# A change to a kernel

A Trainium2 kernel in raw Bass. Each change is traced through the code before it is run; then its result is given, and at the end why.

## The inputs

From the reference program:

~~~python
kernel_name = 'mk_flamingo_gated_d1_seqx_r4_8085e8'
~~~

The reference program's inputs, by name, type and shape:

~~~text
x: float32 [32, 100, 512]
ctx_1024: float32 [32, 361, 256]
g_xattn: float32 [1]
g_ffn: float32 [1]
L0_xattn_Wq: float32 [512, 2048]
L0_xattn_Wk: float32 [256, 2048]
L0_xattn_Wv: float32 [256, 2048]
L0_xattn_Wo: float32 [2048, 512]
L0_xattn_gq: float32 [128]
L0_xattn_gk: float32 [128]
L0_ffn_w_gate: float32 [2048, 512]
L0_ffn_w_up: float32 [2048, 512]
L0_ffn_w_down: float32 [512, 2048]
~~~

## The kernel

This version passes the check below. Parts that the changes do not touch are left out, as marked.

~~~python
import concourse.bass as bass
from concourse import mybir
from contextlib import ExitStack
F32 = mybir.dt.float32
BF16 = mybir.dt.bfloat16
ALU = mybir.AluOpType
ACT = mybir.ActivationFunctionType
AX_X = mybir.AxisListType.X
EPS = 1e-5
ROUND = 1.5 * 2.0 ** 23
QMAX = 127.0
def started(value):
    return not isinstance(value, int) or value > 0
def product(pe, out, w_hi, w_lo, m_hi, m_lo, first, last):
    pe.matmul(out, w_hi, m_hi, start=first, stop=False)
    pe.matmul(out, w_hi, m_lo, start=False, stop=False)
    return pe.matmul(out, w_lo, m_hi, start=False, stop=last)
def attention_block(nc, x, ctx, g_xattn, wq, wk, wv, wo, gq, gk, x1):
    B, SQ, DM = x.shape
    _, SK, DC = ctx.shape
    D = gq.shape[0]
    INNER = wq.shape[1]
    H = INNER // D
    P = 128
    PAIRS = B // 2
    QT = 2 * SQ
    G = 4
    NG = H // G
    UNITS = 2 * NG
    CM = DM // P
    CC = DC // P
    KVT = -(-SK // P)
    KV = [min(P, SK - t * P) for t in range(KVT)]
    SKP = SK + SK % 2
    NT = DM // P
# ... lines 36 to 55 left out
    AT_FIRST = {k: n for n, k in enumerate(first_uses)}
    AT_LOOP = {k: n for n, k in enumerate(shared_uses(True))}
    AT_LAST = {k: n for n, k in enumerate(shared_uses(False))}
    USES = len(AT_LOOP)
    assert USES % 2 == 0
    def use(i, key):
        if isinstance(i, int) and i < 0:
            return AT_FIRST[key], AT_FIRST[key] % 2
        last = isinstance(i, int) and i == PAIRS - 1
        k = (AT_LAST if last else AT_LOOP)[key] + len(first_uses)
        return i * USES + k, k % 2
    def more_queries(u, last_pair):
        return u // 2 + 1 < NG or not last_pair
    def prob_turn(i, u, h):
        last = isinstance(i, int) and i == PAIRS - 1 and u == UNITS - 1
        return i * (2 * G * UNITS) + (2 * G * (u + 1) + h) - (G if last else 0)
    def key_turn(i, u, h):
        first = isinstance(i, int) and i < 0 and u == UNITS
        return i * (2 * G * UNITS) + (2 * G * u - G + h) + (G if first else 0)
    with ExitStack() as stack:
        def sb(name, shape, dt):
            return stack.enter_context(nc.sbuf_tensor(name, shape, dt))
        def sem(name):
            return stack.enter_context(nc.semaphore(name))
# ... lines 80 to 96 left out
        prob = sb("prob", [SQ, 2, G, KVT * P], F32)
# ... lines 98 to 112 left out
        def bank(name):
            return stack.enter_context(nc.psum_tensor(name, [P, 512], F32))
# ... lines 115 to 132 left out
        turned, turn_hi, turn_lo = sem("turned"), sem("turn_hi"), sem("turn_lo")
        scored, nmax_done, nbias_done = sem("scored"), sem("nmax_done"), sem("nbias_done")
        exp_done, rden_done, prob_done = sem("exp_done"), sem("rden_done"), sem("prob_done")
# ... lines 136 to 143 left out
        PER = INNER // DM
        for h in range(0, H, PER):
            pieces.append((wo_heads[:, h:h + PER, :], wo_hi[:, h:h + PER, :], wo_lo[:, h:h + PER, :]))
        def staged(n, like):
            s = stage[:, n % 2, :]
            return s if len(like.shape) == 2 else s.rearrange("p (h n) -> p h n", h=PER)
# ... lines 150 to 155 left out
            def load_ctx(j, b):
                row = (j * 2 + b) * SK
                full = (KVT - 1) * P
                sp.dma_start(ctx_raw[:, b, 0:KVT - 1, :],
                             ctx_rows[bass.ds(row, full), :].rearrange("(t p) d -> p t d", p=P)
                             ).then_inc(ctx_in[b], 16)
                sp.dma_start(ctx_raw[0:KV[-1], b, KVT - 1, :],
                             ctx_rows[bass.ds(row + full, KV[-1]), :]).then_inc(ctx_in[b], 16)
            def load_x(j, b, dst, s):
                sp.dma_start(dst[:, b, :], x_rows[bass.ds((j * 2 + b) * SQ, SQ), :]).then_inc(s[b], 16)
            def store(i, b):
                sp.wait_ge(shared_free, use(i, ("yt", b))[0] + 1)
                sp.dma_start(x1[bass.ds((i * 2 + b) * SQ, SQ), :], xres[:, b, :]).then_inc(x1_out[b], 16)
# ... lines 169 to 196 left out
        def _(eng):
            pe = nc.tensor
            def keys(i, u, t):
                v = u % UNITS
                hg, b, n = v // 2, v % 2, i * (UNITS * KVT) + (KVT * u + t)
                if UNITS <= u < UNITS + 2 and t == 0:
                    eng.wait_ge(shared_free, use(i, ("ctx", b, CC - 1))[0] + 1)
                if started(n - 1):
                    eng.wait_ge(khat_done, n - 1)
                out = keys_ps[(KVT * u + t) % 2][0:KV[t], :]
                for c in range(CC):
                    cols = slice(t * P, t * P + KV[t])
                    last = product(pe, out, ctxT_hi[:, b, c, cols], ctxT_lo[:, b, c, cols],
                                   wk_hi[:, c, hg * 512:(hg + 1) * 512], wk_lo[:, c, hg * 512:(hg + 1) * 512],
                                   c == 0, c == CC - 1)
                last.then_inc(keys_done, 1)
            def turn_keys(i, u, h):
                n = key_turn(i, u, h)
                if h == 0:
                    eng.wait_ge(khat_done, i * (UNITS * KVT) + KVT * (u + 1))
                if started(n - 1):
                    eng.wait_ge(turn_lo, n - 1)
                for t in range(KVT):
                    last = pe.transpose(turn_ps[h % 2][:, t * P:t * P + KV[t]],
                                        khat[0:KV[t], u % 2, t, h * D:(h + 1) * D], ident[0:KV[t], 0:KV[t]])
                last.then_inc(turned, 1)
            def scores(i, u, h):
                b = u % 2
                eng.wait_ge(turn_lo, key_turn(i, u, h) + 1)
                if h >= 2:
                    eng.wait_ge(exp_done, i * (UNITS * G) + (G * u + h - 1))
                qs = slice(b * SQ, (b + 1) * SQ)
                product(pe, score_ps[h % 2][0:SQ, 0:SK], qT_hi[:, h, qs], qT_lo[:, h, qs],
                        kT_hi[:, h, 0:SK], kT_lo[:, h, 0:SK], True, True).then_inc(scored, 1)
            def turn_probs(i, u, h):
                eng.wait_ge(prob_done, i * (UNITS * G) + (G * u + h + 1))
                eng.wait_ge(turn_lo, prob_turn(i, u, h) - 1)
                for t in range(KVT):
                    last = pe.transpose(turn_ps[h % 2][:, t * SQ:(t + 1) * SQ],
                                        prob[:, u % 2, h, t * P:(t + 1) * P], ident[0:SQ, 0:SQ])
                last.then_inc(turned, 1)
            def mixed(i, u, c):
                b = u % 2
                if c == 0:
                    eng.wait_ge(nat_ready, (i * 2 + b + 1) * KVT)
                    eng.wait_ge(turn_lo, prob_turn(i, u, G - 1) + 1)
                n, k = use(i, ("u", u, c))
                if started(n - 1):
                    eng.wait_ge(shared_free, n - 1)
                for t in range(KVT):
                    cols, rows = slice(c * P, (c + 1) * P), slice(0, KV[t])
                    last = product(pe, shared_ps[k][:, 0:G * SQ], nat_hi[rows, b, t, cols], nat_lo[rows, b, t, cols],
                                   pT_hi[rows, t, :], pT_lo[rows, t, :], t == 0, t == KVT - 1)
                last.then_inc(shared_done, 1)
            def turn_ctx(i, b):
                for c in range(CC):
                    n, k = use(i, ("ctx", b, c))
                    if c == 0:
                        eng.wait_ge(ctx_in[b], (i + 2) * 32)
                    if started(n - 1):
                        eng.wait_ge(shared_free, n - 1)
                    for t in range(KVT):
                        last = pe.transpose(shared_ps[k][:, t * P:t * P + KV[t]],
                                            ctx_raw[0:KV[t], b, t, c * P:(c + 1) * P], ident[0:KV[t], 0:KV[t]])
                    last.then_inc(shared_done, 1)
            def turn_x(i, b):
                n, k = use(i, ("x", b))
                eng.wait_ge(xhat_ready, (i + 1) * 2 + b + 1)
                if started(n - 1):
                    eng.wait_ge(shared_free, n - 1)
                for c in range(CM):
                    last = pe.transpose(shared_ps[k][:, c * SQ:(c + 1) * SQ],
                                        xin[:, b, c * P:(c + 1) * P], ident[0:SQ, 0:SQ])
                last.then_inc(shared_done, 1)
            def queries(i, hg, h):
                n, k = use(i, ("q", hg, h))
                if hg == NG and h == 0:
                    eng.wait_ge(shared_free, use(i, ("x", 1))[0] + 1)
                if started(n - 1):
                    eng.wait_ge(shared_free, n - 1)
                cols = slice((hg % NG * G + h) * D, (hg % NG * G + h + 1) * D)
                for c in range(CM):
                    last = product(pe, shared_ps[k][:, 0:QT], wq_hi[:, c, cols], wq_lo[:, c, cols],
                                   xT_hi[:, c, :], xT_lo[:, c, :], c == 0, c == CM - 1)
                last.then_inc(shared_done, 1)
            def query_squares(i, hg):
                n, k = use(i, ("qss", hg))
                eng.wait_ge(q_sq_done, (i * NG + hg + 1) * G)
                eng.wait_ge(shared_free, n - 1)
                for b in range(2):
                    for h in range(G):
                        last = pe.matmul(shared_ps[k][0:SQ, b * G + h:b * G + h + 1],
                                         qsq[:, h, b * SQ:(b + 1) * SQ], ones[:, 0:1], start=True, stop=True)
                last.then_inc(shared_done, 1)
            def heads_out(i, hg, h):
                n, k = use(i, ("o", hg, h))
                if h == 0:
                    eng.wait_ge(shared_free, use(i, ("u", 2 * hg + 1, CC - 1))[0] + 1)
                if started(n - 1):
                    eng.wait_ge(shared_free, n - 1)
                cols = slice((hg * G + h) * D, (hg * G + h + 1) * D)
                for c in range(CC):
                    last = product(pe, shared_ps[k][:, 0:QT], wv_hi[:, c, cols], wv_lo[:, c, cols],
                                   uT_hi[:, c, h, :], uT_lo[:, c, h, :], c == 0, c == CC - 1)
                last.then_inc(shared_done, 1)
            def project(i):
                for m in range(NT):
                    n, k = use(i, ("y", m))
                    if started(n - 1):
                        eng.wait_ge(shared_free, n - 1)
                    for h in range(H):
                        if m == 0 and h == H - 1:
                            eng.wait_ge(shared_free, use(i, ("o", NG - 1, G - 1))[0] + 1)
                        last = product(pe, shared_ps[k][:, 0:QT], wo_hi[:, h, m * P:(m + 1) * P],
                                       wo_lo[:, h, m * P:(m + 1) * P], oT_hi[:, h, :], oT_lo[:, h, :],
                                       h == 0, h == H - 1)
                    last.then_inc(shared_done, 1)
                for b in range(2):
                    n, k = use(i, ("yt", b))
                    eng.wait_ge(shared_free, use(i, ("y", NT - 1))[0] + 1)
                    if started(n - 1):
                        eng.wait_ge(shared_free, n - 1)
                    for m in range(NT):
                        last = pe.transpose(shared_ps[k][0:SQ, m * P:(m + 1) * P],
                                            yT[:, m, b * SQ:(b + 1) * SQ], ident[:, :])
                    last.then_inc(shared_done, 1)
            def side(i, u, h, last_pair):
                if u % 2 == 1:
                    heads_out(i, u // 2, h)
                elif more_queries(u, last_pair):
                    queries(i, u // 2 + 1, h)
            def pair(i, last_pair):
                for u in range(UNITS):
                    ahead1, ahead2, ahead3 = (u + k < UNITS or not last_pair for k in (1, 2, 3))
                    if ahead1:
                        scores(i, u + 1, 0), scores(i, u + 1, 1)
                    mixed(i, u, 0), mixed(i, u, 1)
                    if ahead2:
                        turn_keys(i, u + 2, 0), turn_keys(i, u + 2, 1)
                    if ahead1:
                        scores(i, u + 1, 2), scores(i, u + 1, 3)
                    if ahead3:
                        keys(i, u + 3, 0)
                    side(i, u, 0, last_pair)
                    if ahead2:
                        turn_keys(i, u + 2, 2), turn_keys(i, u + 2, 3)
                    if ahead3:
                        keys(i, u + 3, 1)
                    side(i, u, 1, last_pair)
                    if ahead1:
                        turn_probs(i, u + 1, 0), turn_probs(i, u + 1, 1)
                    if ahead3:
                        keys(i, u + 3, 2)
                    side(i, u, 2, last_pair), side(i, u, 3, last_pair)
                    if ahead1:
                        turn_probs(i, u + 1, 2), turn_probs(i, u + 1, 3)
                    if u % 2 == 0 and more_queries(u, last_pair):
                        query_squares(i, u // 2 + 1)
                    if not last_pair and u in (UNITS - 5, UNITS - 4):
                        turn_ctx(i, u - (UNITS - 5))
                    if not last_pair and u == UNITS - 3:
                        turn_x(i, 0), turn_x(i, 1)
                project(i)
            eng.wait_ge(consts_ready, 4)
            turn_ctx(-1, 0), turn_ctx(-1, 1), turn_x(-1, 0), turn_x(-1, 1)
            eng.wait_ge(w_lo_done, len(pieces))
            for u in range(UNITS, UNITS + 3):
                for t in range(KVT):
                    keys(-1, u, t)
                if u == UNITS:
                    for h in range(G):
                        queries(-1, NG, h)
                    query_squares(-1, NG)
                if u == UNITS + 1:
                    for h in range(G):
                        turn_keys(-1, UNITS, h)
            for h in range(G):
                scores(-1, UNITS, h)
            for h in range(G):
                turn_keys(-1, UNITS + 1, h)
            for h in range(G):
                turn_probs(-1, UNITS, h)
            with eng.Fori(0, PAIRS - 1) as i:
                pair(i, False)
            pair(PAIRS - 1, True)
        @block.scalar
        def _(eng):
            act = nc.scalar
            def copy(out, in_):
                return act.activation(out, in_, ACT.Copy)
            def square_keys(i, u, t):
                n = i * (UNITS * KVT) + (KVT * u + t)
                k = (KVT * u + t) % 2
                eng.wait_ge(keys_done, n + 1)
                act.activation(ksq[0:KV[t], k, :], keys_ps[k][0:KV[t], :], ACT.Square).then_inc(ksq_done, 1)
            def turn_keys_hi(i, u, h):
                eng.wait_ge(turned, key_turn(i, u, h) + 1)
                copy(kT_hi[:, h, 0:SK], turn_ps[h % 2][:, 0:SK]).then_inc(turn_hi, 1)
            def turn_probs_hi(i, u, h):
                eng.wait_ge(turned, prob_turn(i, u, h) + 1)
                copy(pT_hi[:, :, h * SQ:(h + 1) * SQ],
                     turn_ps[h % 2][:, 0:KVT * SQ].rearrange("p (t q) -> p t q", t=KVT)).then_inc(turn_hi, 1)
            def softmax_exp(i, u, h):
                v = u % UNITS
                col, r = G * v + h, (v % 2) * G + h
                eng.wait_ge(nbias_done, i * (UNITS * G) + (G * u + h + 1))
                act.activation(prob[:, v % 2, h, 0:SK], score_ps[h % 2][0:SQ, 0:SK], ACT.Exp,
                               bias=nbias[:, col:col + 1], scale=qrs[:, v // 2 % 2, r:r + 1],
                               accum_out=den[:, col:col + 1]).then_inc(exp_done, 1)
            def normalise(i, u, h):
                col = G * (u % UNITS) + h
                eng.wait_ge(rden_done, i * (UNITS * G) + (G * u + h + 1))
                act.activation(prob[:, u % 2, h, 0:SK], prob[:, u % 2, h, 0:SK], ACT.Copy,
                               scale=rden[:, col:col + 1]).then_inc(prob_done, 1)
            def mixed_hi(i, u, c):
                n, k = use(i, ("u", u, c))
                eng.wait_ge(shared_done, n + 1)
                copy(uT_hi[:, c, :, (u % 2) * SQ:(u % 2 + 1) * SQ],
                     shared_ps[k][:, 0:G * SQ].rearrange("p (h q) -> p h q", h=G)).then_inc(u_hi_done, 1)
            def turn_ctx_hi(i, b):
                for c in range(CC):
                    n, k = use(i, ("ctx", b, c))
                    eng.wait_ge(shared_done, n + 1)
                    copy(ctxT_hi[:, b, c, 0:SK], shared_ps[k][:, 0:SK]).then_inc(ctxT_hi_done, 1)
            def turn_x_hi(i, b):
                n, k = use(i, ("x", b))
                eng.wait_ge(shared_done, n + 1)
                copy(xT_hi[:, :, b * SQ:(b + 1) * SQ],
                     shared_ps[k][:, 0:CM * SQ].rearrange("p (c q) -> p c q", c=CM)).then_inc(xT_hi_done, 1)
            def queries_hi(i, hg, h):
                n, k = use(i, ("q", hg, h))
                eng.wait_ge(shared_done, n + 1)
                act.activation(qsq[:, h, :], shared_ps[k][:, 0:QT], ACT.Square).then_inc(q_sq_done, 1)
                act.activation(qT_hi[:, h, :], shared_ps[k][:, 0:QT], ACT.Copy,
                               scale=gqk[:, 0:1]).then_inc(q_hi_done, 1)
            def heads_out_hi(i, hg, h):
                n, k = use(i, ("o", hg, h))
                eng.wait_ge(shared_done, n + 1)
                copy(oT_hi[:, hg * G + h, :], shared_ps[k][:, 0:QT]).then_inc(o_hi_done, 1)
            def side(i, u, h, last_pair):
                if u % 2 == 1:
                    heads_out_hi(i, u // 2, h)
                elif more_queries(u, last_pair):
                    queries_hi(i, u // 2 + 1, h)
            def pair(i, last_pair):
                for u in range(UNITS):
                    ahead1, ahead2, ahead3 = (u + k < UNITS or not last_pair for k in (1, 2, 3))
                    if ahead1:
                        softmax_exp(i, u + 1, 0), softmax_exp(i, u + 1, 1)
                    mixed_hi(i, u, 0), mixed_hi(i, u, 1)
                    if ahead2:
                        turn_keys_hi(i, u + 2, 0), turn_keys_hi(i, u + 2, 1)
                    if ahead1:
                        softmax_exp(i, u + 1, 2), softmax_exp(i, u + 1, 3)
                    if ahead3:
                        square_keys(i, u + 3, 0)
                    side(i, u, 0, last_pair)
                    if ahead1:
                        normalise(i, u + 1, 0), normalise(i, u + 1, 1)
                    if ahead2:
                        turn_keys_hi(i, u + 2, 2), turn_keys_hi(i, u + 2, 3)
                    if ahead3:
                        square_keys(i, u + 3, 1)
                    side(i, u, 1, last_pair)
                    if ahead1:
                        turn_probs_hi(i, u + 1, 0), turn_probs_hi(i, u + 1, 1)
                        normalise(i, u + 1, 2), normalise(i, u + 1, 3)
                    if ahead3:
                        square_keys(i, u + 3, 2)
                    side(i, u, 2, last_pair), side(i, u, 3, last_pair)
                    if ahead1:
                        turn_probs_hi(i, u + 1, 2), turn_probs_hi(i, u + 1, 3)
                    if not last_pair and u in (UNITS - 5, UNITS - 4):
                        turn_ctx_hi(i, u - (UNITS - 5))
                    if not last_pair and u == UNITS - 3:
                        turn_x_hi(i, 0), turn_x_hi(i, 1)
            eng.wait_ge(small_in, 48)
            act.activation(gate[:, :], g_row[:, 2:3], ACT.Tanh).then_inc(gate_ready, 1)
            turn_ctx_hi(-1, 0), turn_ctx_hi(-1, 1), turn_x_hi(-1, 0), turn_x_hi(-1, 1)
            for n, (src, hi, lo) in enumerate(pieces):
                eng.wait_ge(w_in[n % 2], 16 * (n // 2 + 1))
                copy(hi, staged(n, hi)).then_inc(w_hi_done, 1)
            eng.wait_ge(gqk_ready, 1)
            for u in range(UNITS, UNITS + 3):
                for t in range(KVT):
                    square_keys(-1, u, t)
                if u == UNITS:
                    for h in range(G):
                        queries_hi(-1, NG, h)
                if u == UNITS + 1:
                    for h in range(G):
                        turn_keys_hi(-1, UNITS, h)
            for h in range(G):
                softmax_exp(-1, UNITS, h)
                normalise(-1, UNITS, h)
            for h in range(G):
                turn_keys_hi(-1, UNITS + 1, h)
            for h in range(G):
                turn_probs_hi(-1, UNITS, h)
            with eng.Fori(0, PAIRS - 1) as i:
                pair(i, False)
            pair(PAIRS - 1, True)
        @block.vector
        def _(eng):
            dve = nc.vector
            def low(out, in_, hi):
                return dve.tensor_tensor(out, in_, hi, ALU.subtract)
            def sum_keys(i, u, t):
                n = i * (UNITS * KVT) + (KVT * u + t)
                k = (KVT * u + t) % 2
                eng.wait_ge(ksq_done, n + 1)
                dve.tensor_reduce(kss[0:KV[t], k, :], ksq[0:KV[t], k, :].rearrange("p (h d) -> p h d", h=G),
                                  AX_X, ALU.add).then_inc(kss_done, 1)
            def scale_keys(i, u, t):
                n = i * (UNITS * KVT) + (KVT * u + t)
                k = (KVT * u + t) % 2
                eng.wait_ge(krs_done, n + 1)
                rs = krs[0:KV[t], k, :].unsqueeze(2).broadcast_to([KV[t], G, D])
                dve.tensor_tensor(khat[0:KV[t], u % 2, t, :].rearrange("p (h d) -> p h d", h=G),
                                  keys_ps[k][0:KV[t], :].rearrange("p (h d) -> p h d", h=G),
                                  rs, ALU.mult).then_inc(khat_done, 1)
            def turn_keys_lo(i, u, h):
                eng.wait_ge(turn_hi, key_turn(i, u, h) + 1)
                low(kT_lo[:, h, 0:SK], turn_ps[h % 2][:, 0:SK], kT_hi[:, h, 0:SK]).then_inc(turn_lo, 1)
            def turn_probs_lo(i, u, h):
                eng.wait_ge(turn_hi, prob_turn(i, u, h) + 1)
                cols = slice(h * SQ, (h + 1) * SQ)
                low(pT_lo[:, :, cols], turn_ps[h % 2][:, 0:KVT * SQ].rearrange("p (t q) -> p t q", t=KVT),
                    pT_hi[:, :, cols]).then_inc(turn_lo, 1)
            def row_max(i, u, h):
                v = u % UNITS
                col, r, n = G * v + h, (v % 2) * G + h, i * (UNITS * G) + (G * u + h + 1)
                if h == 0:
                    eng.wait_ge(qrs_done, i * NG + u // 2 + 1)
                eng.wait_ge(scored, n)
                dve.tensor_reduce(nmax[:, col:col + 1], score_ps[h % 2][0:SQ, 0:SK], AX_X, ALU.max,
                                  negate=True).then_inc(nmax_done, 1)
                eng.wait_ge(nmax_done, n)
                dve.tensor_tensor(nbias[:, col:col + 1], nmax[:, col:col + 1], qrs[:, v // 2 % 2, r:r + 1],
                                  ALU.mult).then_inc(nbias_done, 1)
            def row_sum(i, u, h):
                col = G * (u % UNITS) + h
                eng.wait_ge(exp_done, i * (UNITS * G) + (G * u + h + 1))
                dve.reciprocal(rden[:, col:col + 1], den[:, col:col + 1]).then_inc(rden_done, 1)
            def mixed_lo(i, u, c):
                n, k = use(i, ("u", u, c))
                eng.wait_ge(u_hi_done, i * (UNITS * CC) + (u * CC + c + 1))
                cols = slice((u % 2) * SQ, (u % 2 + 1) * SQ)
                low(uT_lo[:, c, :, cols], shared_ps[k][:, 0:G * SQ].rearrange("p (h q) -> p h q", h=G),
                    uT_hi[:, c, :, cols]).then_inc(shared_free, 1)
            def turn_ctx_lo(i, b):
                for c in range(CC):
                    n, k = use(i, ("ctx", b, c))
                    eng.wait_ge(ctxT_hi_done, ((i + 1) * 2 + b) * CC + c + 1)
                    low(ctxT_lo[:, b, c, 0:SK], shared_ps[k][:, 0:SK],
                        ctxT_hi[:, b, c, 0:SK]).then_inc(shared_free, 1)
            def turn_x_lo(i, b):
                n, k = use(i, ("x", b))
                eng.wait_ge(xT_hi_done, (i + 1) * 2 + b + 1)
                cols = slice(b * SQ, (b + 1) * SQ)
                low(xT_lo[:, :, cols], shared_ps[k][:, 0:CM * SQ].rearrange("p (c q) -> p c q", c=CM),
                    xT_hi[:, :, cols]).then_inc(shared_free, 1)
            def x_stats(i, b):
                eng.wait_ge(x_in[b], (i + 2) * 16)
                dve.bn_stats(ln_st[:, b, :], xin[:, b, :]).then_inc(ln_st_done, 1)
                eng.wait_ge(ln_st_done, (i + 1) * 2 + b + 1)
                eng.sem_inc(dve_passed, 1)
                dve.bn_aggr(ln_mv[:, b, :], ln_st[:, b, :]).then_inc(ln_mv_done, 1)
            def layernorm(i, b):
                eng.wait_ge(ln_rstd_done, (i + 1) * 2 + b + 1)
                dve.tensor_scalar(xin[:, b, :], xin[:, b, :], ln_mv[:, b, 0:1], ln_rstd[:, b:b + 1],
                                  ALU.subtract, ALU.mult).then_inc(xhat_ready, 1)
            def queries_lo(i, hg, h):
                n, k = use(i, ("q", hg, h))
                eng.wait_ge(q_hi_done, (i * NG + hg) * G + h + 1)
                dve.scalar_tensor_tensor(out=qT_lo[:, h, :], in0=shared_ps[k][:, 0:QT], scalar=gqk[:, 0:1],
                                         in1=qT_hi[:, h, :], op0=ALU.mult,
                                         op1=ALU.subtract).then_inc(shared_free, 1)
            def query_squares_out(i, hg):
                n, k = use(i, ("qss", hg))
                eng.wait_ge(shared_done, n + 1)
                dve.tensor_scalar(qvar[:, :], shared_ps[k][0:SQ, 0:2 * G], D * EPS, None,
                                  ALU.add).then_inc(shared_free, 1)
            def heads_out_lo(i, hg, h):
                n, k = use(i, ("o", hg, h))
                eng.wait_ge(o_hi_done, i * H + hg * G + h + 1)
                low(oT_lo[:, hg * G + h, :], shared_ps[k][:, 0:QT],
                    oT_hi[:, hg * G + h, :]).then_inc(shared_free, 1)
            def residual(i):
                for m in range(NT):
                    n, k = use(i, ("y", m))
                    eng.wait_ge(shared_done, n + 1)
                    dve.tensor_copy(yT[:, m, :], shared_ps[k][:, 0:QT]).then_inc(shared_free, 1)
                for b in range(2):
                    n, k = use(i, ("yt", b))
                    eng.wait_ge(shared_done, n + 1)
                    eng.wait_ge(xres_in[b], i * 16 + 16)
                    dve.scalar_tensor_tensor(out=xres[:, b, :], in0=shared_ps[k][0:SQ, :], scalar=gate[0:SQ, 0:1],
                                             in1=xres[:, b, :], op0=ALU.mult,
                                             op1=ALU.add).then_inc(shared_free, 1)
            def side(i, u, h, last_pair):
                if u % 2 == 1:
                    heads_out_lo(i, u // 2, h)
                elif more_queries(u, last_pair):
                    queries_lo(i, u // 2 + 1, h)
            def pair(i, last_pair):
                for u in range(UNITS):
                    ahead1, ahead2, ahead3 = (u + k < UNITS or not last_pair for k in (1, 2, 3))
                    if ahead1:
                        row_max(i, u + 1, 0), row_max(i, u + 1, 1)
                    if ahead2:
                        scale_keys(i, u + 2, 2)
                    mixed_lo(i, u, 0), mixed_lo(i, u, 1)
                    if ahead2:
                        turn_keys_lo(i, u + 2, 0), turn_keys_lo(i, u + 2, 1)
                    if ahead1:
                        row_sum(i, u + 1, 0), row_sum(i, u + 1, 1)
                        row_max(i, u + 1, 2), row_max(i, u + 1, 3)
                    if ahead3:
                        sum_keys(i, u + 3, 0)
                    side(i, u, 0, last_pair)
                    if ahead1:
                        row_sum(i, u + 1, 2), row_sum(i, u + 1, 3)
                    if ahead2:
                        turn_keys_lo(i, u + 2, 2), turn_keys_lo(i, u + 2, 3)
                    if ahead3:
                        scale_keys(i, u + 3, 0)
                        sum_keys(i, u + 3, 1)
                    side(i, u, 1, last_pair)
                    if ahead1:
                        turn_probs_lo(i, u + 1, 0), turn_probs_lo(i, u + 1, 1)
                    if ahead3:
                        scale_keys(i, u + 3, 1)
                        sum_keys(i, u + 3, 2)
                    side(i, u, 2, last_pair), side(i, u, 3, last_pair)
                    if ahead1:
                        turn_probs_lo(i, u + 1, 2), turn_probs_lo(i, u + 1, 3)
                    if u % 2 == 0 and more_queries(u, last_pair):
                        query_squares_out(i, u // 2 + 1)
                    if not last_pair and u in (UNITS - 5, UNITS - 4):
                        turn_ctx_lo(i, u - (UNITS - 5))
                    if not last_pair and u == UNITS - 3:
                        turn_x_lo(i, 0), turn_x_lo(i, 1)
                    if not last_pair and u in (3, 4):
                        layernorm(i, u - 3)
                    if not last_pair and u in (2, 3):
                        x_stats(i, u - 2)
                residual(i)
            x_stats(-1, 0), x_stats(-1, 1)
            layernorm(-1, 0), layernorm(-1, 1)
            eng.wait_ge(small_in, 48)
            dve.tensor_tensor(gqk[:, :], g_row[:, 0:1], g_row[:, 1:2], ALU.mult).then_inc(gqk_ready, 1)
            turn_ctx_lo(-1, 0), turn_ctx_lo(-1, 1), turn_x_lo(-1, 0), turn_x_lo(-1, 1)
            for n, (src, hi, lo) in enumerate(pieces):
                eng.wait_ge(w_hi_done, n + 1)
                low(lo, staged(n, hi), hi).then_inc(w_lo_done, 1)
            eng.wait_ge(gqk_ready, 1)
            eng.wait_ge(gate_ready, 1)
            for u in range(UNITS, UNITS + 3):
                for t in range(KVT):
                    sum_keys(-1, u, t)
                    if (u, t) != (UNITS + 2, KVT - 1):
                        scale_keys(-1, u, t)
                if u == UNITS:
                    for h in range(G):
                        queries_lo(-1, NG, h)
                    query_squares_out(-1, NG)
                if u == UNITS + 1:
                    for h in range(G):
                        turn_keys_lo(-1, UNITS, h)
            for h in range(G):
                row_max(-1, UNITS, h)
                row_sum(-1, UNITS, h)
            for h in range(G):
                turn_keys_lo(-1, UNITS + 1, h)
            for h in range(G):
                turn_probs_lo(-1, UNITS, h)
            with eng.Fori(0, PAIRS - 1) as i:
                pair(i, False)
            pair(PAIRS - 1, True)
        @block.gpsimd
        def _(eng):
            pool = nc.gpsimd
            def key_scale(i, u, t):
                n = i * (UNITS * KVT) + (KVT * u + t)
                k = (KVT * u + t) % 2
                eng.wait_ge(kss_done, n + 1)
                eng.sem_inc(pool_passed, 1)
                pool.tensor_scalar(kvar[0:KV[t], k, :], kss[0:KV[t], k, :], 1.0 / D, EPS,
                                   ALU.mult, ALU.add).then_inc(kvar_done, 1)
                eng.wait_ge(kvar_done, n + 1)
                pool.tensor_tensor(krs[0:KV[t], k, :], kvar[0:KV[t], k, :], minus_half[0:KV[t], 0:G],
                                   ALU.pow).then_inc(krs_done, 1)
            def query_scale(i, hg):
                n, k = use(i, ("qss", hg))
                eng.wait_ge(shared_free, n + 1)
                pool.tensor_tensor(qrs[:, hg % 2, :], qvar[:, :], minus_half[0:SQ, :], ALU.pow).then_inc(qrs_done, 1)
            def deviation(i, b):
                n = (i + 1) * 2 + b + 1
                eng.wait_ge(ln_mv_done, n)
                eng.sem_inc(pool_passed, 1)
                pool.tensor_scalar(ln_var[:, b:b + 1], ln_mv[:, b, 1:2], EPS, None,
                                   ALU.add).then_inc(ln_var_done, 1)
                eng.wait_ge(ln_var_done, n)
                pool.tensor_tensor(ln_rstd[:, b:b + 1], ln_var[:, b:b + 1], minus_half[0:SQ, 0:1],
                                   ALU.pow).then_inc(ln_rstd_done, 1)
            def split_ctx(i, b, t):
                if t == 0:
                    eng.wait_ge(ctx_in[b], (i + 2) * 32)
                    eng.sem_inc(pool_passed, 1)
                    if not (isinstance(i, int) and i < 0):
                        eng.wait_ge(shared_done, use(i, ("u", UNITS - 2 + b, CC - 1))[0] + 1)
                        eng.sem_inc(pool_passed, 1)
                raw = ctx_raw[0:KV[t], b, t, :]
                pool.tensor_copy(nat_hi[0:KV[t], b, t, :], raw).then_inc(nat_hi_done, 1)
                eng.wait_ge(nat_hi_done, ((i + 1) * 2 + b) * KVT + t + 1)
                pool.tensor_tensor(nat_lo[0:KV[t], b, t, :], raw, nat_hi[0:KV[t], b, t, :],
                                          ALU.subtract).then_inc(nat_ready, 1)
            def pair(i, last_pair):
                for u in range(UNITS):
                    ahead1, ahead2, ahead3 = (u + k < UNITS or not last_pair for k in (1, 2, 3))
                    for t in range(KVT):
                        if not last_pair and u >= UNITS - 2:
                            split_ctx(i, u - (UNITS - 2), t)
                        if ahead3:
                            key_scale(i, u + 3, t)
                    if u % 2 == 0 and more_queries(u, last_pair):
                        query_scale(i, u // 2 + 1)
                    if not last_pair and u in (2, 3):
                        deviation(i, u - 2)
            pool.memset(ident[:, :], 0.0).then_inc(ident_zero, 1)
# ... lines 728 to 746 left out
def ffn_block(nc, x1, g_ffn, w_gate, w_up, w_down, out):
    TOK, DM = x1.shape
    F = w_gate.shape[0]
    P = 128
    TILES = TOK // P
    CM, FT = DM // P, F // P
    CH = 512
    FC = F // CH
    OB = CH // P
    AC = 4
    WIDE = FT * DM
    assert TOK % P == 0 and TILES % 2 == 1 and TILES > 3
    TURNS = (TILES - 3) // 2
    with ExitStack() as stack:
        def sb(name, shape, dt):
            return stack.enter_context(nc.sbuf_tensor(name, shape, dt))
        def sem(name):
            return stack.enter_context(nc.semaphore(name))
# ... lines 765 to 785 left out
        def bank(name):
            return stack.enter_context(nc.psum_tensor(name, [P, CH], F32))
# ... lines 788 to 806 left out
        def steps(eng, step):
            with eng.Fori(0, TURNS) as j:
                for s in range(2):
                    step(j * 2 + s, s, True, True)
            for t in range(2 * TURNS, TILES):
                step(t, t % 2, t + 1 < TILES, t + 2 < TILES)
        block = stack.enter_context(nc.Block())
        @block.sync
        def _(sp):
            sp.dma_start(gate[:, 0:1], g_ffn.partition_broadcast(P)).then_inc(small_in, 16)
            def load(t, s, dst, done):
                sp.dma_start(dst[:, s, :], x1[bass.ds(t * P, P), :]).then_inc(done[s], 16)
            def step(t, s, ahead1, ahead2):
                if ahead2 and not (isinstance(t, int) and t + 3 >= TILES):
                    sp.wait_ge(xq_done, t + 2)
                    load(t + 3, 1 - s, xin, xin_in)
                sp.wait_ge(res_done, t + 2)
                sp.dma_start(out[bass.ds(t * P, P), :], xres[:, s, :]).then_inc(out_done[s], 16)
                if ahead2:
                    sp.wait_ge(out_done[s], (t - s) * 8 + 16)
                    load(t + 2, s, xres, xres_in)
# ... lines 828 to 842 left out
        def _(eng):
# ... lines 844 to 851 left out
            def deviation(t):
                eng.wait_ge(mv_done, t + 1)
                eng.sem_inc(pool_passed, 1)
                pool.tensor_scalar(var[:, :], mv[:, 1:2], EPS, None, ALU.add).then_inc(var_done, 1)
                eng.wait_ge(var_done, t + 1)
                pool.tensor_tensor(rstd[:, :], var[:, :], minus_half[:, :], ALU.pow).then_inc(rstd_done, 1)
            def step(t, s, ahead1, ahead2):
                if ahead2 and not (isinstance(t, int) and t + 3 >= TILES):
                    deviation(t + 3)
            deviation(0), deviation(1), deviation(2)
            steps(eng, step)
        @block.tensor
        def _(eng):
            pe = nc.tensor
            eng.wait_ge(consts_ready, 3)
            def total(w):
                cols = slice(w * AC, (w + 1) * AC)
                eng.wait_ge(abs_done, (w + 1) * AC)
                if w > 0:
                    eng.wait_ge(wtot_done, w)
                pe.matmul(down_ps[:, cols], ones[:, :], asum[:, cols], start=True, stop=True).then_inc(total_done, 1)
# ... lines 873 to 887 left out
            def turn_x(t, s):
                eng.wait_ge(xq_done, t + 1)
                if started(t):
                    eng.wait_ge(xqT_done, t)
                for c in range(CM):
                    last = pe.transpose(x_ps[:, c * P:(c + 1) * P], xq[:, c * P:(c + 1) * P], ident[:, :])
                last.then_inc(xq_turned, 1)
            def gate_up(t, s):
                eng.wait_ge(xqT_done, t + 1)
                for f in range(FC):
                    for w, ps, free, done in ((gT, gate_ps, sil_done, gate_done), (uT, up_ps, hid_done, up_done)):
                        if started(t * FC + (f - 1)):
                            eng.wait_ge(free, t * FC + (f - 1))
                        for c in range(CM):
                            last = pe.matmul(ps[f % 2][:, :], xqT[:, s, c, :], w[:, c, f * CH:(f + 1) * CH],
                                             start=c == 0, stop=c == CM - 1)
                        last.then_inc(done, 1)
            def turn_hidden(t, s):
                eng.wait_ge(hq_done, t + 1)
                for o in range(FT // OB):
                    if o >= 2:
                        eng.wait_ge(hT_done, t * (FT // OB) + (o - 1))
                    for k in range(OB):
                        last = pe.transpose(turn_ps[o % 2][:, k * P:(k + 1) * P],
                                            hid[:, s, (o * OB + k) * P:(o * OB + k + 1) * P], ident[:, :])
                    last.then_inc(h_turned, 1)
            def down(t, s):
                eng.wait_ge(res_done, t + 1)
                for f in range(FT):
                    if f % OB == 0:
                        eng.wait_ge(hT_done, t * (FT // OB) + (f // OB + 1))
                    last = pe.matmul(down_ps[:, :], hT[:, f, :], dT[:, f, :], start=f == 0, stop=f == FT - 1)
                last.then_inc(down_done, 1)
            def step(t, s, ahead1, ahead2):
                if ahead1:
                    gate_up(t + 1, 1 - s)
                if ahead2:
                    turn_x(t + 2, s)
                turn_hidden(t, s)
                down(t, s)
# ... lines 928 to 933 left out
        def _(eng):
# ... lines 935 to 938 left out
            def abs_sums(w):
                for a in range(AC):
                    k = w * AC + a
                    if a % (AC // 2) == 0:
                        eng.wait_ge(w_in[2 * w + a // (AC // 2)], 16)
                    if started(k - 1):
                        eng.wait_ge(abs_done, k - 1)
                    act.activation(hid[:, k % 2, 0:piece], flat[w][:, a * piece:(a + 1) * piece], ACT.Abs,
                                   accum_out=asum[:, k:k + 1]).then_inc(abs_done, 1)
# ... lines 948 to 958 left out
            def turn_x(t, s):
                eng.wait_ge(xq_turned, t + 1)
                act.activation(xqT[:, s, :, :], x_ps[:, :].rearrange("p (c q) -> p c q", c=CM), ACT.Copy,
                               bias=-ROUND).then_inc(xqT_done, 1)
            def gate_up(t, s):
                eng.wait_ge(gus_done, t + 1)
                for f in range(FC):
                    eng.wait_ge(gate_done, t * FC + (f + 1))
                    if started(t * FC + (f - 1)):
                        eng.wait_ge(hid_done, t * FC + (f - 1))
                    act.activation(sil[:, f % 2, :], gate_ps[f % 2][:, :], ACT.Silu,
                                   scale=gus[:, s, 0:1]).then_inc(sil_done, 1)
            def turn_hidden(t, s):
                for o in range(FT // OB):
                    eng.wait_ge(h_turned, t * (FT // OB) + (o + 1))
                    act.activation(hT[:, o * OB:(o + 1) * OB, :],
                                   turn_ps[o % 2][:, :].rearrange("p (c q) -> p c q", c=OB), ACT.Copy,
                                   bias=-ROUND).then_inc(hT_done, 1)
            def step(t, s, ahead1, ahead2):
                if ahead1:
                    gate_up(t + 1, 1 - s)
                if ahead2:
                    turn_x(t + 2, s)
                turn_hidden(t, s)
# ... lines 983 to 987 left out
        def _(eng):
            dve = nc.vector
            def x_stats(t, s):
                eng.wait_ge(xin_in[s], (t - s) * 8 + 16)
                dve.bn_stats(st[:, :], xin[:, s, :]).then_inc(st_done, 1)
                eng.wait_ge(st_done, t + 1)
                eng.sem_inc(dve_passed, 1)
                dve.bn_aggr(mv[:, :], st[:, :]).then_inc(mv_done, 1)
# ... lines 996 to 1011 left out
            def hidden(t, s):
                eng.wait_ge(gus_done, t + 1)
                for f in range(FC):
                    cols = slice(f * CH, (f + 1) * CH)
                    eng.wait_ge(up_done, t * FC + (f + 1))
                    eng.wait_ge(sil_done, t * FC + (f + 1))
                    dve.scalar_tensor_tensor(out=hid[:, s, cols], in0=up_ps[f % 2][:, :], scalar=gus[:, s, 1:2],
                                             in1=sil[:, f % 2, :], op0=ALU.mult, op1=ALU.mult).then_inc(hid_done, 1)
                    eng.wait_ge(hid_done, t * FC + (f + 1))
                    dve.tensor_reduce(hmaxs[:, f:f + 1], hid[:, s, cols], AX_X, ALU.max,
                                      apply_absolute_value=True).then_inc(hmaxs_done, 1)
            def hidden_quant(t, s):
                eng.wait_ge(hmaxs_done, (t + 1) * FC)
                dve.tensor_reduce(hmax[:, :], hmaxs[:, :], AX_X, ALU.max).then_inc(hmax_done, 1)
                eng.wait_ge(hmax_done, t + 1)
                dve.tensor_scalar(hstep[:, :], hmax[:, :], EPS, 1.0 / QMAX, ALU.max, ALU.mult).then_inc(hstep_done, 1)
                eng.wait_ge(hstep_done, t + 1)
                dve.reciprocal(hinv[:, :], hstep[:, :]).then_inc(hinv_done, 1)
                dve.tensor_scalar(ds[:, s:s + 1], hstep[:, :], gdown[:, 0:1], None, ALU.mult).then_inc(ds_done, 1)
                eng.wait_ge(hinv_done, t + 1)
                dve.tensor_scalar(hid[:, s, :], hid[:, s, :], hinv[:, 0:1], ROUND,
                                  ALU.mult, ALU.add).then_inc(hq_done, 1)
            def residual(t, s):
                eng.wait_ge(down_done, t + 1)
                eng.wait_ge(ds_done, t + 1)
                eng.wait_ge(xres_in[s], (t - s) * 8 + 16)
                dve.scalar_tensor_tensor(out=xres[:, s, :], in0=down_ps[:, :], scalar=ds[:, s:s + 1],
                                         in1=xres[:, s, :], op0=ALU.mult, op1=ALU.add).then_inc(res_done, 1)
            def step(t, s, ahead1, ahead2):
                if ahead2:
                    x_quant(t + 2, s)
                if ahead1:
                    hidden(t + 1, 1 - s)
                    hidden_quant(t + 1, 1 - s)
                if ahead2 and not (isinstance(t, int) and t + 3 >= TILES):
                    x_stats(t + 3, 1 - s)
                residual(t, s)
# ... lines 1049 to 1079 left out
def build(nc, x, ctx, g_xattn, g_ffn, wq, wk, wv, wo, gq, gk, w_gate, w_up, w_down, out):
    B, SQ, DM = x.shape
    x1 = nc.dram_tensor("x1_rows", [B * SQ, DM], F32, kind="Internal").ap()
    attention_block(nc, x, ctx, g_xattn, wq, wk, wv, wo, gq, gk, x1)
    ffn_block(nc, x1, g_ffn, w_gate, w_up, w_down, out.rearrange("b s d -> (b s) d"))
_INS = ["x", "ctx_1024", "g_xattn", "g_ffn", "L0_xattn_Wq", "L0_xattn_Wk", "L0_xattn_Wv", "L0_xattn_Wo",
        "L0_xattn_gq", "L0_xattn_gk", "L0_ffn_w_gate", "L0_ffn_w_up", "L0_ffn_w_down"]
def kernel(**inputs):
# ... lines 1088 to 1092 left out
    for name in _INS:
        a = np.ascontiguousarray(inputs[name])
        arrays[f"in_{name}"] = a
        args.append(nc.dram_tensor(f"in_{name}", a.shape, mybir.dt.from_np(a.dtype), kind="ExternalInput").ap())
    out = nc.dram_tensor("out", inputs["x"].shape, F32, kind="ExternalOutput").ap()
# ... lines 1098 to 1101 left out
~~~

## The check

Each version is built for the chip and then run in the instruction-level simulator with its race detector on. The run must end, and the outputs must be finite and agree with the reference within bounds. A version can fail by a data race, a semaphore race, a deadlock, NaN or inf, wrong values, a read of memory that it has not written, or a refusal by the build. The simulator fills memory that was never written with NaN and refuses most reads of bytes that still belong to an earlier tile.

## Change 1, to the kernel above

~~~diff
--- before.py
+++ after.py
@@ -332,22 +332,30 @@
                         scores(i, u + 1, 0), scores(i, u + 1, 1)
                     mixed(i, u, 0), mixed(i, u, 1)
                     if ahead2:
-                        turn_keys(i, u + 2, 0), turn_keys(i, u + 2, 1)
-                    if ahead1:
-                        scores(i, u + 1, 2), scores(i, u + 1, 3)
+                        turn_keys(i, u + 2, 0)
+                    if ahead1:
+                        scores(i, u + 1, 2)
+                    if ahead2:
+                        turn_keys(i, u + 2, 1)
                     if ahead3:
                         keys(i, u + 3, 0)
-                    side(i, u, 0, last_pair)
-                    if ahead2:
-                        turn_keys(i, u + 2, 2), turn_keys(i, u + 2, 3)
+                    if ahead1:
+                        scores(i, u + 1, 3)
+                    if ahead2:
+                        turn_keys(i, u + 2, 2)
+                    side(i, u, 0, last_pair), side(i, u, 1, last_pair)
+                    if ahead2:
+                        turn_keys(i, u + 2, 3)
                     if ahead3:
                         keys(i, u + 3, 1)
-                    side(i, u, 1, last_pair)
-                    if ahead1:
-                        turn_probs(i, u + 1, 0), turn_probs(i, u + 1, 1)
+                    side(i, u, 2, last_pair)
+                    if ahead1:
+                        turn_probs(i, u + 1, 0)
+                    side(i, u, 3, last_pair)
+                    if ahead1:
+                        turn_probs(i, u + 1, 1)
                     if ahead3:
                         keys(i, u + 3, 2)
-                    side(i, u, 2, last_pair), side(i, u, 3, last_pair)
                     if ahead1:
                         turn_probs(i, u + 1, 2), turn_probs(i, u + 1, 3)
                     if u % 2 == 0 and more_queries(u, last_pair):
@@ -442,30 +450,40 @@
                 for u in range(UNITS):
                     ahead1, ahead2, ahead3 = (u + k < UNITS or not last_pair for k in (1, 2, 3))
                     if ahead1:
-                        softmax_exp(i, u + 1, 0), softmax_exp(i, u + 1, 1)
-                    mixed_hi(i, u, 0), mixed_hi(i, u, 1)
-                    if ahead2:
-                        turn_keys_hi(i, u + 2, 0), turn_keys_hi(i, u + 2, 1)
-                    if ahead1:
-                        softmax_exp(i, u + 1, 2), softmax_exp(i, u + 1, 3)
+                        softmax_exp(i, u + 1, 0)
+                    mixed_hi(i, u, 0)
+                    if ahead1:
+                        softmax_exp(i, u + 1, 1)
+                    if ahead2:
+                        turn_keys_hi(i, u + 2, 0)
+                    mixed_hi(i, u, 1)
+                    if ahead2:
+                        turn_keys_hi(i, u + 2, 1)
+                    if ahead1:
+                        normalise(i, u + 1, 0)
                     if ahead3:
                         square_keys(i, u + 3, 0)
-                    side(i, u, 0, last_pair)
-                    if ahead1:
-                        normalise(i, u + 1, 0), normalise(i, u + 1, 1)
-                    if ahead2:
-                        turn_keys_hi(i, u + 2, 2), turn_keys_hi(i, u + 2, 3)
+                    if ahead1:
+                        softmax_exp(i, u + 1, 2)
+                    if ahead2:
+                        turn_keys_hi(i, u + 2, 2)
+                    side(i, u, 0, last_pair), side(i, u, 1, last_pair)
+                    if ahead1:
+                        softmax_exp(i, u + 1, 3)
+                    if ahead2:
+                        turn_keys_hi(i, u + 2, 3)
+                    if ahead1:
+                        normalise(i, u + 1, 1), normalise(i, u + 1, 3)
                     if ahead3:
                         square_keys(i, u + 3, 1)
-                    side(i, u, 1, last_pair)
-                    if ahead1:
-                        turn_probs_hi(i, u + 1, 0), turn_probs_hi(i, u + 1, 1)
-                        normalise(i, u + 1, 2), normalise(i, u + 1, 3)
+                    side(i, u, 2, last_pair)
+                    if ahead1:
+                        turn_probs_hi(i, u + 1, 0), turn_probs_hi(i, u + 1, 1), normalise(i, u + 1, 2)
+                    side(i, u, 3, last_pair)
+                    if ahead1:
+                        turn_probs_hi(i, u + 1, 2), turn_probs_hi(i, u + 1, 3)
                     if ahead3:
                         square_keys(i, u + 3, 2)
-                    side(i, u, 2, last_pair), side(i, u, 3, last_pair)
-                    if ahead1:
-                        turn_probs_hi(i, u + 1, 2), turn_probs_hi(i, u + 1, 3)
                     if not last_pair and u in (UNITS - 5, UNITS - 4):
                         turn_ctx_hi(i, u - (UNITS - 5))
                     if not last_pair and u == UNITS - 3:
@@ -603,36 +621,45 @@
                 for u in range(UNITS):
                     ahead1, ahead2, ahead3 = (u + k < UNITS or not last_pair for k in (1, 2, 3))
                     if ahead1:
-                        row_max(i, u + 1, 0), row_max(i, u + 1, 1)
+                        row_max(i, u + 1, 0)
                     if ahead2:
                         scale_keys(i, u + 2, 2)
-                    mixed_lo(i, u, 0), mixed_lo(i, u, 1)
-                    if ahead2:
-                        turn_keys_lo(i, u + 2, 0), turn_keys_lo(i, u + 2, 1)
-                    if ahead1:
-                        row_sum(i, u + 1, 0), row_sum(i, u + 1, 1)
-                        row_max(i, u + 1, 2), row_max(i, u + 1, 3)
+                    if ahead1:
+                        row_max(i, u + 1, 1), row_sum(i, u + 1, 0)
+                    mixed_lo(i, u, 0)
+                    if ahead2:
+                        turn_keys_lo(i, u + 2, 0)
+                    if ahead1:
+                        row_max(i, u + 1, 2)
+                    mixed_lo(i, u, 1)
+                    if ahead2:
+                        turn_keys_lo(i, u + 2, 1)
                     if ahead3:
                         sum_keys(i, u + 3, 0)
+                    if ahead1:
+                        row_max(i, u + 1, 3), row_sum(i, u + 1, 1), row_sum(i, u + 1, 2)
                     side(i, u, 0, last_pair)
-                    if ahead1:
-                        row_sum(i, u + 1, 2), row_sum(i, u + 1, 3)
-                    if ahead2:
-                        turn_keys_lo(i, u + 2, 2), turn_keys_lo(i, u + 2, 3)
+                    if ahead2:
+                        turn_keys_lo(i, u + 2, 2)
+                    if ahead1:
+                        row_sum(i, u + 1, 3)
                     if ahead3:
                         scale_keys(i, u + 3, 0)
-                        sum_keys(i, u + 3, 1)
                     side(i, u, 1, last_pair)
+                    if ahead2:
+                        turn_keys_lo(i, u + 2, 3)
+                    side(i, u, 2, last_pair)
                     if ahead1:
                         turn_probs_lo(i, u + 1, 0), turn_probs_lo(i, u + 1, 1)
                     if ahead3:
-                        scale_keys(i, u + 3, 1)
-                        sum_keys(i, u + 3, 2)
-                    side(i, u, 2, last_pair), side(i, u, 3, last_pair)
+                        sum_keys(i, u + 3, 1)
+                    side(i, u, 3, last_pair)
                     if ahead1:
                         turn_probs_lo(i, u + 1, 2), turn_probs_lo(i, u + 1, 3)
                     if u % 2 == 0 and more_queries(u, last_pair):
                         query_squares_out(i, u // 2 + 1)
+                    if ahead3:
+                        sum_keys(i, u + 3, 2), scale_keys(i, u + 3, 1)
                     if not last_pair and u in (UNITS - 5, UNITS - 4):
                         turn_ctx_lo(i, u - (UNITS - 5))
                     if not last_pair and u == UNITS - 3:
~~~

### Trace

1. The diff, hunk by hunk.
- Tensor engine, `pair`: `turn_keys`, `scores`, `keys`, `side` and `turn_probs` are interleaved in a new order. This touches `turn_ps`, `score_ps`, `keys_ps`, `shared_ps` and the semaphores `turned`, `scored`, `keys_done`, `shared_done`.
- Scalar engine, `pair`: `softmax_exp`, `mixed_hi`, `turn_keys_hi`, `normalise`, `square_keys`, `side` and `turn_probs_hi` are reordered. `normalise` now runs as 0, then 1, 3, then 2. This touches `prob`, `kT_hi`, `pT_hi`, `uT_hi` and `exp_done`, `prob_done`, `turn_hi`, `u_hi_done`, `ksq_done`.
- Vector engine, `pair`: `row_max`, `row_sum`, `mixed_lo`, the turn functions, `sum_keys`, `scale_keys` and `side` are reordered. This touches `nmax`, `nbias`, `rden`, `kss`, `khat`, `shared_free`, `turn_lo`.
- No function body, shape, buffer or operand changes, so no space sum and no new operand check arises.

2. Does every counted semaphore still get its increments in the order that its waits assume?
- `turned`, `turn_hi`, `turn_lo`: all three engines take keys(u+2) h = 0, 1, 2, 3 and then probs(u+1) h = 0, 1, 2, 3. This matches `key_turn` = 2G(u+2)-G+h and `prob_turn` = 2G(u+2)+h.
- `shared_done` and `shared_free`: mixed 0, 1, side 0, 1, 2, 3, then squares, on all engines as before. `shared_uses` is left out, but the relative order of shared users is unchanged.
- `keys_done`, `ksq_done`, `kss_done`: t = 0, 1, 2. `khat_done`: (u+2,2), (u+3,0), (u+3,1), consecutive.
- `scored`, `nbias_done`, `exp_done`, `rden_done`: h = 0, 1, 2, 3.
- `prob_done`: h = 0, 1, 3, 2. This one is out of order and goes to step 6.

3. Can the new tensor order hang? One steady unit is followed with KVT = 3 (the code turns keys with t = 0, 1, 2) and G = 4.
- `scores` 2 waits for exp 0; exp 0 needs `row_max` 0, first on the Vector queue. `scores` 3 waits for exp 1, which needs `row_max` 1. That comes after `scale_keys(u+2, 2)`, whose `krs` comes from `sum_keys(u+2, 2)` in the previous unit.
- `turn_keys` 2 waits for the low part of key 0. That sits behind `row_sum` 0 and `mixed_lo` 0, which need exp 0 and `mixed` 0, both earlier on the tensor queue.
- `side` 0 in an odd unit needs `mixed_lo` 1, behind `row_max` 2, which needs `scores` 2, already issued.
- `softmax_exp` 3 is behind side 1 on the Scalar queue. Side 1 on the tensor queue needs only shared uses up to `mixed` 1 freed, so exp 3 proceeds and `row_sum` 3 follows.
- `normalise` 3 needs `rden_done` at 4 within the unit. `row_sum` 3 is ahead of `scale_keys(u+3, 0)`, so nothing loops back.
- `turn_probs` 0 needs `prob_done` 1 and key 2's low part; side 3 needs side 1 freed; `turn_probs` 1 needs key 3's low part, which precedes side 2 on the Vector queue.
- `keys` 2 needs `scale_keys(u+3, 0)`, before side 1 on the Vector queue. `sum_keys` 2 now precedes `scale_keys` 1, and `krs` for t = 1 depends only on `sum_keys` 1.
- Pool takes key scales 0, 1, 2 and then `query_scale`; the Vector queue does the squares before `sum_keys` 2, so both waits are fed.
No cycle appears.

4. Are the two-deep key buffers still protected? `sum_keys` 2 writes the `kss` slot of t = 0. It waits for `ksq_done`, which needs `keys` 2, which waits for `khat_done` covering `scale_keys` 0; that in turn followed Pool's read of `kss` slot 0. The next unit's `keys` 0 waits for `khat_done` covering t = 1, so moving `scale_keys` 1 to the end still gates `keys_ps`, `ksq` and `kss`. Closed by `eng.wait_ge(khat_done, n - 1)`.

5. Are `kT_hi` and `score_ps` protected? `turn_keys_hi` h overwrites `kT_hi[:, h]` after its transpose is counted. On the tensor queue `scores` 0 and 1 precede transpose 0, `scores` 2 precedes transpose 1, and `scores` 3 precedes transpose 2. The Trainium skill's TensorE page states that matmuls start and complete in program order, so every reader is finished. `score_ps` bank 0 is rewritten by `scores` 2 after `exp_done` covers exp 0. In the next unit `scores` 0 follows `turn_probs` 3, which waited for all four `normalise` increments and so for exp 2 as well.

6. Does `prob_done` still name the head that a reader needs? The reader is `eng.wait_ge(prob_done, i * (UNITS * G) + (G * u + h + 1))`, followed by a transpose of `prob[:, u % 2, h, ...]`. Take i = 0, u = 0 in `pair`, so unit 1: the base is 4.
- The Scalar queue raises `prob_done` to 5 with `normalise` 0, to 6 with `normalise` 1, to 7 with `normalise` 3 and to 8 with `normalise` 2.
- `turn_probs(0, 1, 0)` waits for 5: head 0 is written. `turn_probs(0, 1, 1)` waits for 6: head 1 is written.
- `turn_probs(0, 1, 2)` waits for 7, reached when head 3 is normalised. Head 2 is not yet normalised.
- `turn_probs(0, 1, 3)` waits for 8, by which time both are done.

7. Does another wait hold `turn_probs` 2 until `normalise` 2? Its second wait is `eng.wait_ge(turn_lo, prob_turn(i, u, h) - 1)`, with `prob_turn(0, 1, 2)` = 18, so the value is 17: the low part of prob 0. That needs `turn_probs_hi` 0 only. On the Scalar queue the order is `turn_probs_hi` 0, `turn_probs_hi` 1, `normalise` 2, so `normalise` 2 lies beyond what `turn_lo` = 17 shows. Between `turn_probs` 1 and 2 the tensor queue holds only `keys(i, u + 3, 2)`, whose wait is on `khat_done` for `scale_keys` 0, placed on the Vector queue before any prob turn. Side 3 waits for shared uses up to side 1, also earlier. Nothing the tensor engine has seen implies that `normalise` 2 has completed.

8. Do the accesses conflict? `normalise` 2 reads and writes `prob[:, 1, 2, 0:SK]` in place on the Scalar engine, and the transpose reads `prob[:, 1, 2, t*P:(t+1)*P]` on the tensor engine. The bytes are the same. The Trainium skill's overview says that engines run in parallel and synchronise only through semaphores, so this read and write are unordered. The pattern recurs in each unit with `ahead1`; the last trip also lacks `keys` 2 in its final units, so no work separates the two turns.

9. Could it show as a semaphore race instead? All `prob_done` increments come from one engine in a fixed order, so the value 7 always has the same origin; the fault is the memory it covers. The bytes have been written by exp 2, so they are no unwritten read. Values might also be wrong if the unnormalised row is read, but the unordered pair exists on every schedule and comes first under a race detector.

10. Weighing: no cycle and no space or operand fault was found. The one fault is the swapped `normalise` order 3 before 2 against a count that assumes head order, leaving the head-2 transpose unordered with its writer. The forecast is a data race on `prob`.

Verdict before the run: it fails with a data race (chance of passing: 3 in 100).

### Result

The version failed with a data race.

~~~text
RaceCondition: Single-core race (core 0)
READ(prob) without proper synchronization with prior op WRITE(prob) which is Activation instruction #80, but this READ is only synchronized with Activation instructions through #78.
Prior Instruction I-3473 : ACT Activation wait:S[rden_done]>=R[Activation_tmp_3431] out=[dt.float32@prob_set+2304:[[3072, 100], [1, 361]]] in=[dt.float32@prob_set+2304:[[3072, 100], [1, 361]], 0, dt.float32@rden_set+6:[[32, 100], [1, 1]], 0] func=ActivationFunctionType.Copy  update:S[prob_done]++1
Current Instruction I-623 :  PE Matmult wait:S[turn_lo]>=R[PE_tmp_620] out=[dt.float32@turn_ps0_set:[[512, 128], [1, 100]]] in=[dt.float32@ident_set:[[128, 100], [1, 100]], dt.float32@prob_set+2304:[[3072, 100], [1, 128]]] start_tensor_calc=True stop_tensor_calc=True is_transpose=True tile_size=(128, 128) tile_position=(0, 0) 
~~~

## Trying a fix

Step 6 of the trace found this. I-623 is the transpose of head 2 (`prob_set+2304`), waiting through `prob_done` at 7; I-3473 is `normalise` 2, Activation #80. The read is synchronized only through #78, because `normalise` 3 supplied the count. Increments must follow head order again.

~~~diff
--- before.py
+++ after.py
@@ -474,10 +474,10 @@
                         turn_keys_hi(i, u + 2, 3)
                     if ahead1:
-                        normalise(i, u + 1, 1), normalise(i, u + 1, 3)
+                        normalise(i, u + 1, 1), normalise(i, u + 1, 2)
                     if ahead3:
                         square_keys(i, u + 3, 1)
                     side(i, u, 2, last_pair)
                     if ahead1:
-                        turn_probs_hi(i, u + 1, 0), turn_probs_hi(i, u + 1, 1), normalise(i, u + 1, 2)
+                        turn_probs_hi(i, u + 1, 0), turn_probs_hi(i, u + 1, 1), normalise(i, u + 1, 3)
                     side(i, u, 3, last_pair)
                     if ahead1:
~~~

The count of `prob_done` now rises for heads 0, 1, 2, 3, so each transpose waits for its own head. `normalise` 2 needs only `row_sum` 2, which precedes `row_sum` 3. `normalise` 3 follows `turn_probs_hi` 1, whose transpose does not need head 3, so no cycle arises. Totals stay equal. The remaining risk is a second fault in the interleaving hidden by the first; the recounted key, score and shared buffers show none. Chance of passing: 93 in 100.

The patched version passed the check.

The run confirms that ordered `normalise` calls cure the race in the simulator; nothing was run on a chip. Only the placing of `normalise` 3 before 2 is given up; the rest of the interleaving stays. One clause of the try is wrong: "synchronized only through #78, because `normalise` 3 supplied the count". `normalise` 3 lies further back on the Scalar queue; #78 is `turn_probs_hi` 0, reached through the `turn_lo` wait.

## Why change 1 failed

The deciding rule is in the code: `eng.wait_ge(prob_done, i * (UNITS * G) + (G * u + h + 1))` names a head only if the heads finish in order. Before the change `normalise` ran as 0, 1, 2, 3, and that order was the protection. The overview page says engines run in parallel and synchronise only through semaphores, so a chip could transpose unnormalised values too (not run).

The trace in hindsight. Steps 6 and 7 decided it, and the message matches them in unit, head and the `turn_lo` bound. Step 9's "The bytes have been written by exp 2" is false for part of the read: exp writes `0:SK`, which is 361 columns in the message, while the three transposes read 3·128 = 384. The remaining 23 have their writer, if any, in left-out lines. Step 8's "The bytes are the same" fails for those 23 columns too, though the other 361 overlap. Step 3's "exp 0 and `mixed` 0, both earlier on the tensor queue" is false for exp 0, which runs on the Scalar engine; what comes earlier on the tensor queue is `scores` 0, which feeds it. None of these alters the finding. Step 2 rested partly on the left-out `shared_uses`. The patched version keeps the remaining reordering and passed, which settles in the simulator the hang and buffer doubts of steps 3 to 5.

To carry over. When calls that each add one to a counted semaphore are reordered, check for each reader that waits for n that its item is still among the first n increments, and if not, whether another wait of that reader, or an earlier wait on its engine, covers the item.
